# A change to a kernel

A Trainium2 kernel in raw Bass. Each change is traced through the code before it is run; then its result is given, and at the end why.

## The inputs

The reference program's inputs, by name, type and shape:

~~~text
L0_attn_x: float32 [2, 1024, 256]
L0_attn_Wq: float32 [256, 256]
L0_attn_Wk: float32 [256, 256]
L0_attn_Wv: float32 [256, 256]
L0_attn_Wo: float32 [256, 256]
L0_ffn_w_gate_up: float32 [2048, 256]
L0_ffn_w_down: float32 [256, 1024]
L1_attn_Wq: float32 [2048, 256]
L1_attn_Wk: float32 [512, 256]
L1_attn_Wv: float32 [512, 256]
L1_attn_Wo: float32 [256, 2048]
L1_attn_Wkc: float32 [32, 128]
L1_attn_Wgslc: float32 [16, 256]
L1_attn_Wgswa: float32 [16, 256]
L1_ffn_w_gate: float32 [1024, 256]
L1_ffn_w_up: float32 [1024, 256]
L1_ffn_w_down: float32 [256, 1024]
L2_attn_W_in: float32 [256, 4640]
L2_attn_b_in: float32 [4640]
L2_attn_conv_w: float32 [2560, 4]
L2_attn_conv_b: float32 [2560]
L2_attn_A_log: float32 [32]
L2_attn_D_param: float32 [32]
L2_attn_dt_bias: float32 [32]
L2_attn_norm_w: float32 [2048]
L2_attn_W_out: float32 [2048, 256]
L2_attn_b_out: float32 [256]
L2_attn_mup_vector: float32 [4640]
L2_ffn_w1: float32 [704, 256]
L2_ffn_w2: float32 [704, 256]
L2_ffn_w3: float32 [256, 704]
L3_attn_Ws: float32 [256, 32]
L3_attn_Wa: float32 [256, 32]
L3_attn_Wo: float32 [256, 256]
L3_attn_bo: float32 [256]
L3_ffn_router_w: float32 [256, 16]
L3_ffn_W1: float32 [16, 256, 512]
L3_ffn_W2: float32 [16, 512, 256]
~~~

## The kernel

This version passes the check below. Parts that the changes do not touch are left out, as marked.

~~~python
import numpy as np
from contextlib import ExitStack
import concourse.bass as bass
from concourse import mybir
F32 = mybir.dt.float32
U32 = mybir.dt.uint32
I32 = mybir.dt.int32
F32R = mybir.dt.float32r
ALU = mybir.AluOpType
ACT = mybir.ActivationFunctionType
AX = mybir.AxisListType
T = 2048
NT = 16
D = 256
NEG = -1.0e30
X0, XNT0, CONST0, WA0, WF0, WK0, EX0, END = 0, 4096, 8192, 9216, 22224, 28672, 52000, 53200
# ... lines 17 to 19 left out
class Signal:
    def __init__(self, sem, base):
        self.sem, self.base = sem, base
class Waits:
    def __init__(self, engine):
        self.engine, self.had = engine, {}
    def wait_ge(self, signal, n):
        n = n + signal.base if n > 0 else 0
        if n > self.had.get(signal.sem.name, 0):
            self.had[signal.sem.name] = n
            self.engine.wait_ge(signal.sem, n)
class Slots:
    def __init__(self, n):
        self.n, self.at, self.freed = n, -1, [None] * n
    def take(self, name, count):
        self.at = (self.at + 1) % self.n
        before, self.freed[self.at] = self.freed[self.at], (name, count)
        return self.at, before
class Order:
    def __init__(self):
        self.steps, self.count, self.no = [], {}, {}
    def add(self, *step):
        n = self.count.get(step[0], 0)
        self.count[step[0]] = n + 1
        self.no[step] = n
        self.steps.append(step)
class Tally:
    def __init__(self):
        self.n, self.at = 0, {}
    def add(self, *key):
        self.n += 1
        self.at[key] = self.n
class Net:
    def __init__(self, nc, ctx, ins, outs):
        self.nc, self.ctx, self.ins, self.outs = nc, ctx, ins, outs
# ... lines 55 to 60 left out
        self.PS = ctx.enter_context(nc.psum_tensor("ps", [128, 8, 512], F32))
# ... lines 62 to 64 left out
        self.X = self.sb(X0, 16, 256)
        self.XNT = self.sb(XNT0, 2, 2048)
# ... lines 67 to 69 left out
        self.eps = self.sb(CONST0 + 384, 1)
        self.misc = CONST0 + 400
    def flag(self, name, total):
        if name not in self.sems:
            self.sems[name] = self.ctx.enter_context(self.nc.semaphore(name))
            self.made[name] = 0
        base = self.made[name]
        self.made[name] += total
        return Signal(self.sems[name], base)
# ... lines 79 to 91 left out
    def sb(self, at, *shape):
        if at >= R0:
            return self.view(self.back, at - R0, shape)
        return self.view(self.front, at, shape)
# ... lines 96 to 100 left out
    def dve(self, e, w):
        pass
# ... lines 103 to 106 left out
class Barrier(Stage):
    def __init__(self, net):
        self.all = net.flag("all_done", 4)
    def pe(self, e, w):
        e.drain().then_inc(self.all.sem, 1)
        w.wait_ge(self.all, 4)
    def act(self, e, w):
        e.drain().then_inc(self.all.sem, 1)
        w.wait_ge(self.all, 4)
    def dve(self, e, w):
        e.drain().then_inc(self.all.sem, 1)
        w.wait_ge(self.all, 4)
    def pool(self, e, w):
        e.drain().then_inc(self.all.sem, 1)
        w.wait_ge(self.all, 4)
    def sp(self, e, w):
        w.wait_ge(self.all, 4)
# ... lines 124 to 130 stand in the diff
        w.wait_ge(self.const, 2)
    def act(self, e, w):
# ... lines 133 to 139 stand in the diff
        e.memset(k.eps, 1e-5)
        e.memset(k.ident, 0.0).then_inc(self.blank.sem, 1)
        e.memset(k.mask, 0.0).then_inc(self.blank.sem, 1)
        w.wait_ge(self.blank, 2)
        e.affine_select(out=k.ident, in_=k.ident, compare_op=ALU.not_equal, fill=1.0, base=0, pattern=[[-1, 128]],
                        channel_multiplier=1).then_inc(self.const.sem, 1)
        e.affine_select(out=k.mask, in_=k.mask, compare_op=ALU.is_ge, fill=NEG, base=0, pattern=[[-1, 128]],
# ... lines 147 to 153 stand in the diff
        self.total = 16 * (len(pairs) + more)
        self.arrived = net.flag(name, self.total)
    def sp(self, e, w):
# ... lines 157 to 178 stand in the diff
            for c in range(2):
# ... lines 180 to 211 stand in the diff
        self.tmp = [net.sb(work + 512 * i, 512) for i in range(3)]
        self.H = [net.sb(work + 1536 + 4096 * i, 8, 512) for i in range(2)]
        self.order = Order()
        for tt in range(5):
            if tt < 4:
                for f in range(8):
                    self.order.add("up", tt, f)
            if tt > 0:
                for i in (0, 2):
                    self.order.add("down", tt - 1, i)
        self.g = net.flag("f_gate", 32)
        self.u = net.flag("f_up", 32)
        self.s = net.flag("f_silu", 32)
        self.m = net.flag("f_mul", 32)
        self.d = net.flag("f_down", 8)
        self.x = net.flag("f_added", 8)
    def pe(self, e, w):
        PS, XNT = self.net.PS, self.net.XNT
        w.wait_ge(self.load.arrived, self.load.total)
        for step in self.order.steps:
# ... lines 232 to 260 left out
    def dve(self, e, w):
        X, PS = self.net.X, self.net.PS
        for step in self.order.steps:
            n = self.order.no[step]
            if step[0] == "up":
                _, tt, f = step
                w.wait_ge(self.s, n + 1)
                w.wait_ge(self.u, n + 1)
                w.wait_ge(self.d, 2 * (tt - 1))
                e.tensor_tensor(self.H[tt % 2][:, f, :], self.tmp[n % 3], PS[:, 2 + n % 2, :],
                                ALU.mult).then_inc(self.m.sem, 1)
            else:
                _, tt, i = step
                x = X[:, tt * 4 + i:tt * 4 + i + 2, :]
                w.wait_ge(self.d, n + 1)
                e.tensor_tensor(x, x, PS[:, 4 + n % 4, :].rearrange("p (a b) -> p a b", a=2),
                                ALU.add).then_inc(self.x.sem, 1)
class Heads(Stage):
    def __init__(self, net, gates):
        self.net, self.gates = net, gates
        self.units = [(b, g, qt) for b in range(2) for g in range(4) for qt in range(8)]
        order = self.order = Order()
# ... lines 283 to 355 left out
        sb = net.sb
# ... lines 357 to 359 left out
        work = WK0 + (13568 if gates else 13312)
# ... lines 361 to 372 left out
        i, before = self.bank[key]
# ... lines 374 to 417 left out
    def dve_score(self, e, w, n, h):
# ... lines 419 to 425 left out
        e.tensor_reduce(st[:, 0, h:h + 1], s[:, :nk], AX.X, ALU.max, negate=True).then_inc(self.mx.sem, 1)
    def dve_end(self, e, w, n, h):
# ... lines 428 to 430 left out
        e.reciprocal(st[:, 2, h:h + 1], st[:, 1, h:h + 1]).then_inc(self.rc.sem, 1)
# ... lines 432 to 448 left out
    def dve_out(self, e, w, step):
        _, group, i = step
        m = self.order.no[step]
        x = self.net.X[:, (group // 4) * 8 + i:(group // 4) * 8 + i + 2, :]
        w.wait_ge(self.ou, m + 1)
        e.tensor_tensor(x, x, self.net.PS[:, 4 + self.bank[step][0], :].rearrange("p (a b) -> p a b", a=2),
                        ALU.add).then_inc(self.ox.sem, 1)
class Zeros0(Stage):
# ... lines 457 to 468 stand in the diff
        e.memset(h.M.bitcast(F32), 0.0)
        e.tensor_copy(h.identr, net.ident)
        e.tensor_copy(h.maskr, net.mask)
        for i in range(4):
# ... lines 473 to 479 stand in the diff
        sb, sbr = net.sb, net.sbr
# ... lines 481 to 490 left out
        self.V = sb(WA0 + 10240, 8, 288)
        self.rc = sb(WA0 + 12544, 4, 4)
        self.low = [sb(WF0 + 4096 + 1024 * i, 1024) for i in range(2)]
        self.nm = [sb(net.misc + 32 * i, 2, 4, 4) for i in range(2)]
        at = WK0
        self.QS = net.view(net.rounded, at - R0, (8, 1024)).rearrange("p (s h) t -> p s h t", s=2)
        self.KS = net.view(net.rounded, at + 8192 - R0, (8, 1024)).rearrange("p (s h) t -> p s h t", s=2)
        self.high = [sbr(at + 16384 + 1024 * i, 1024) for i in range(2)]
        self.M = sbr(at + 18432, 4, 4, 32)
        self.identr, self.maskr = (sbr(at + 18944 + 128 * i, 128) for i in range(2))
        self.work = at + 19200
        self.PT = [sb(at + 19200 + 2048 * i, 4, 512) for i in range(2)]
        self.load = Load(net, "w_attn", [(self.W[0][0], "l0_wq"), (self.W[0][1], "l0_wqs"), (self.W[1][0], "l0_wk"),
                                         (self.W[1][1], "l0_wks"), (self.Wv, "l0_wv"), (self.Wo, "l0_wo"),
                                         (self.Tc, "l0_tc"), (self.Ts, "l0_ts")])
    def plan(self, net, ffn):
        self.ffn = ffn
        order = self.order = Order()
        units = self.units = [(b, G, z, q) for b in range(2) for G in range(2) for z, q in ((0, 0), (0, 1), (1, 1), (1, 0))]
        def merge(*lists):
            at = [((i + 0.5) / len(l) * r, n, i) for n, (l, r) in enumerate(lists) for i in range(len(l))]
            for _, n, i in sorted(at):
                order.add(*lists[n][0][i])
        def proj(k):
# ... lines 515 to 520 stand in the diff
            for j in range(self.blocks(u)):
                out += [("s2", u, j, 0)] + [("pv", u, j - 1)] * (j > 0) + [("s2", u, j, 1)]
            return out + [("pv", u, j), ("o", u)]
        def outs(b):
# ... lines 525 to 534 stand in the diff
            if u == 8:
                for i in range(8):
                    order.add("v", 1, i)
            lists = [(second(u), 1)]
            if u < 15:
                lists.append((first(u + 1), 0.85))
            if u == 8:
# ... lines 542 to 551 stand in the diff
        order.add("ot", 15)
        for s in outs(1):
            order.add(*s)
        p, a, d, g = Tally(), Tally(), Tally(), Tally()
        self.pn, self.an, self.dn, self.gn = p.at, a.at, d.at, g.at
        ring = Slots(3)
        self.slot = {}
        for step in order.steps:
            kind = step[0]
            if kind == "proj":
# ... lines 562 to 591 left out
            elif kind == "s2":
                p.add(*step)
                a.add(*step)
                if self.cut(*step[1:3]) is not None:
# ... lines 596 to 599 left out
                a.add(*step)
        self.products = net.flag("a_products", p.n)
# ... lines 602 to 608 stand in the diff
    def cut(self, u, j):
        c = j - 4 * self.units[u][3]
# ... lines 611 to 613 left out
    def take(self, w, key):
        i, before = self.slot[key]
        if before:
            if "a" in before[0]:
                w.wait_ge(self.activations, self.an[before[1]])
            if "d" in before[0]:
                w.wait_ge(self.results, self.dn[before[1]])
# ... lines 621 to 629 stand in the diff
        net, PS, XNT, P = self.net, self.net.PS, self.net.XNT, self.products
        w.wait_ge(self.load.arrived, self.load.total)
        w.wait_ge(self.scaled, 2)
        for step in self.order.steps:
            kind = step[0]
            if kind == "proj":
                _, k, x, tt = step
                tok = slice(k // 2 * 1024 + tt * 512, k // 2 * 1024 + tt * 512 + 512)
                c = slice(k % 2 * 128, k % 2 * 128 + 128)
# ... lines 639 to 643 left out
            elif kind == "v":
                _, b, i = step
                o = self.take(w, step)
                tok = slice(b * 1024 + i * 128, b * 1024 + i * 128 + 128)
                for j in range(2):
                    t = e.matmul(o[:, 0:256], XNT[:, j, tok], self.Wv[:, j, :], start=(j == 0), stop=(j == 1))
                t.then_inc(P.sem, 1)
            elif kind == "s1":
# ... lines 652 to 654 left out
                n = min(512, nk - 512 * r)
                last = 512 * r + n == nk
# ... lines 657 to 663 stand in the diff
                    t = e.matmul(o[:, n - 128:n], self.identr, self.maskr, start=False, stop=True, skip_group_check=True)
                t.then_inc(P.sem, 1)
            elif kind == "mt":
# ... lines 667 to 673 left out
            elif kind == "s2":
# ... lines 675 to 678 left out
                if j > 0:
                    w.wait_ge(self.activations, self.an["s2", u, j - 1, a])
                elif u > 0:
                    w.wait_ge(self.activations, self.an["s2", u - 1, self.blocks(u - 1) - 1, a])
                w.wait_ge(self.activations, self.an["mt", u])
                w.wait_ge(self.results, self.dn["mt", u])
# ... lines 685 to 688 left out
            elif kind == "pv":
# ... lines 690 to 692 left out
                if self.cut(u, j) is None:
                    w.wait_ge(self.activations, self.an["s2", u, j, 1])
                else:
                    w.wait_ge(self.pooled, self.gn["s2", u, j, 1])
                w.wait_ge(self.activations, self.an["v", b, 7])
                if u > 0:
                    w.wait_ge(self.activations, self.an["o", u - 1])
# ... lines 700 to 704 left out
            elif kind == "ot":
                u = step[1]
                o = self.take(w, step)
                w.wait_ge(self.activations, self.an["o", u])
# ... lines 709 to 720 left out
            elif kind == "out":
                _, b, i = step
                o = self.take(w, step)
                w.wait_ge(self.activations, self.an["at", b, i])
# ... lines 725 to 729 left out
    def act(self, e, w):
        PS, A = self.net.PS, self.activations
        w.wait_ge(self.load.arrived, self.load.total)
        for i in range(2):
            e.activation(self.W[0][i], self.W[0][i], ACT.Copy, scale=0.25).then_inc(self.scaled.sem, 1)
        for step in self.order.steps:
            kind = step[0]
# ... lines 737 to 745 stand in the diff
                if b > 0:
                    w.wait_ge(self.products, self.pn[self.last("pv", 7)])
                e.activation(self.V[:, i, 0:272].rearrange("p (h c) -> p h c", h=16)[:, :, 0:16],
                             self.bank(step)[:, 0:256].rearrange("p (h d) -> p h d", h=16), ACT.Copy).then_inc(A.sem, 1)
            elif kind == "mt":
                u = step[1]
                q = self.units[u][3]
                w.wait_ge(self.products, self.pn[step])
                for h in range(2):
                    t = e.activation(self.QS[32 * h:32 * h + 2, u // 2 % 2, h, q * 512:q * 512 + 512],
                                     self.bank(step)[32 * h:32 * h + 2, :], ACT.Copy)
                t.then_inc(A.sem, 1)
            elif kind == "s2":
                _, u, j, a = step
                c = self.begin(u, j)
                w.wait_ge(self.products, self.pn[step])
                if j > 1:
                    w.wait_ge(self.products, self.pn["pv", u, j - 2])
                elif u > 0:
                    w.wait_ge(self.products, self.pn["pv", u - 1, self.blocks(u - 1) - 2 + j])
                e.activation(self.PT[j % 2][:, 2 * a:2 * a + 2, c:512], PS[:, 2 * a:2 * a + 2, c:512],
                             ACT.Exp).then_inc(A.sem, 1)
            elif kind == "o":
                u = step[1]
                w.wait_ge(self.products, self.pn[self.last("pv", u)])
                if u > 1:
                    w.wait_ge(self.products, self.pn["ot", u - 2])
                e.activation(self.Os[u % 2], PS[:, 4, :], ACT.Copy).then_inc(A.sem, 1)
            elif kind == "at":
                _, b, i = step
                w.wait_ge(self.products, self.pn[step])
                if (b, i) != (0, 0):
                    w.wait_ge(self.products, self.pn[("out", b, i - 2) if i else ("out", 0, 6)])
                e.activation(self.aT.rearrange("p j k c -> p (j k c)"), self.bank(step), ACT.Copy).then_inc(A.sem, 1)
    def dve(self, e, w):
        D, X = self.results, self.net.X
        w.wait_ge(self.load.arrived, self.load.total)
        for step in self.order.steps:
            kind = step[0]
            if kind == "proj":
                _, k, x, tt = step
                o = slice(tt * 512, tt * 512 + 512)
                w.wait_ge(self.products, self.pn[step + (0,)])
# ... lines 789 to 805 left out
            elif kind == "max":
# ... lines 807 to 813 left out
                if u > 0:
                    w.wait_ge(self.products, self.pn["mt", u - 1])
                e.tensor_copy(self.M[:, :, :, 0], nm[:, 0]).then_inc(D.sem, 1)
                w.wait_ge(D, self.dn["high", u])
                e.tensor_tensor(self.M[:, :, :, 1], nm[:, 0], self.M[:, :, :, 0], ALU.subtract).then_inc(D.sem, 1)
            elif kind == "mt":
                u = step[1]
                q = self.units[u][3]
                w.wait_ge(self.products, self.pn[step])
# ... lines 823 to 826 left out
            elif kind == "ot":
# ... lines 828 to 830 left out
                w.wait_ge(self.products, self.pn[step])
                if u > 0:
                    w.wait_ge(D, self.dn["ot", u - 1])
                e.reciprocal(self.rc, o[:, :, :, 16]).then_inc(D.sem, 1)
                w.wait_ge(D, self.dn["recip", u])
                if b > 0:
                    w.wait_ge(self.products, self.pn["at", 0, 6])
# ... lines 838 to 841 left out
            elif kind == "out":
                _, b, i = step
                x = X[:, b * 8 + i:b * 8 + i + 2, :]
                w.wait_ge(self.products, self.pn[step])
                e.tensor_tensor(x, x, self.bank(step).rearrange("p (a b) -> p a b", a=2), ALU.add).then_inc(D.sem, 1)
    def pool(self, e, w):
        G = self.pooled
        for step in self.order.steps:
            kind = step[0]
            if kind == "proj":
                _, k, x, tt = step
                o = slice(tt * 512, tt * 512 + 512)
# ... lines 854 to 861 stand in the diff
                c = self.cut(u, j)
                p = self.PT[j % 2][:, 2 * a:2 * a + 2, c:c + 128]
# ... lines 864 to 887 stand in the diff
class Heads1(Heads):
    def __init__(self, net):
        sb = net.sb
        self.Wq = sb(WA0, 2, 2048)
        self.Wk, self.Wv = sb(WA0 + 4096, 2, 512), sb(WA0 + 5120, 2, 512)
        self.Wo = sb(WA0 + 6144, 16, 256)
        self.Tc, self.Ts = sb(WA0 + 10240, 1024), sb(WA0 + 11264, 1024)
        self.Wg = sb(WA0 + 12288, 2, 32)
        self.tmp = [sb(EX0 + 512 * i, 512) for i in range(2)]
        self.V = sb(WK0 + 5120, 8, 512)
        self.G = sb(WK0 + 13312, 16, 16)
        self.sg = sb(WK0 + 13568, 16, 32)
        self.scale = float(np.float32(1.0) / np.sqrt(np.float32(128.0)))
        self.load = Load(net, "w_attn", [(self.Wq, "l1_wq"), (self.Wk, "l1_wk"), (self.Wv, "l1_wv"),
                                         (self.Wo, "l1_wo"), (self.Tc, "l1_tc"), (self.Ts, "l1_ts"),
                                         (self.Wg, "l1_wg")])
    def plan(self, net):
        Heads.__init__(self, net, True)
    def pe(self, e, w):
        net, PS, XNT = self.net, self.net.PS, self.net.XNT
        w.wait_ge(self.load.arrived, self.load.total)
# ... lines 909 to 914 left out
        for step in self.order.steps:
# ... lines 916 to 964 left out
        PS = self.net.PS
# ... lines 966 to 970 left out
        for step in self.order.steps:
# ... lines 972 to 991 left out
        PS = self.net.PS
        w.wait_ge(self.sig, 16)
        e.tensor_tensor(self.G, self.sg[:, :, 0:16], self.sg[:, :, 16:32], ALU.add).then_inc(self.gate.sem, 1)
        for step in self.order.steps:
# ... lines 996 to 1019 left out
        for step in self.order.steps:
# ... lines 1021 to 1034 left out
class Clear(Stage):
    def __init__(self, net):
        self.net = net
        self.zero = net.sb(CONST0 + 784, 128)
        self.blank = net.flag("clear_blank", 1)
        self.done = net.flag("clear_done", 16)
# ... lines 1041 to 1046 left out
class Mamba(Stage):
    def __init__(self, net):
        self.net = net
        sb, m = net.sb, net.misc
# ... lines 1051 to 1082 left out
        self.load = Load(net, "w_attn", [(self.Win, "l2_win"), (self.Wout, "l2_wout"), (self.vec, "l2_vec"),
                                         (self.dv, "l2_dt"), (self.bout, "l2_bout")])
class MambaBias(Stage):
    def __init__(self, net, mem):
        self.net, self.mem = net, mem
        self.read = net.flag("b_read", 1)
    def dve(self, e, w):
        m = self.mem
        w.wait_ge(m.load.arrived, m.load.total)
        e.tensor_tensor(m.bm, m.bin, m.mup, ALU.mult)
        e.drain().then_inc(self.read.sem, 1)
    def pool(self, e, w):
        net, m = self.net, self.mem
# ... lines 1096 to 1101 left out
class MambaSteps(Stage):
    def __init__(self, net, mem):
        self.net, self.m = net, mem
        s = net.flag
        self.mm = s("d_mm", 1)
        self.lin = s("d_lin", 5)
        self.exp = s("d_exp", 2)
        self.chain = s("d_chain", 24)
        self.a_in = s("d_a_in", 1)
        self.a = s("d_a", 1)
        self.turned = s("d_turned", 4)
        self.r = s("d_rows", 4)
        self.prod = s("d_products", 17)
        self.high = s("d_high", 4)
    def pe(self, e, w):
        net, m = self.net, self.m
# ... lines 1118 to 1131 left out
        net, m = self.net, self.m
# ... lines 1133 to 1144 left out
        net, m = self.net, self.m
# ... lines 1146 to 1205 left out
class MambaScan(Stage):
    def __init__(self, net, mem):
        self.net, self.m = net, mem
        order = self.order = Order()
# ... lines 1210 to 1225 left out
        for n, (b, g, c4) in enumerate(halves):
# ... lines 1227 to 1237 left out
            lists = [(main(n), 1)]
# ... lines 1239 to 1247 left out
        self.pn, self.an, self.dn, self.gn = p.at, a.at, d.at, g.at
        ring_a, ring_b = Slots(2), Slots(3)
        self.slot = {}
        for step in order.steps:
# ... lines 1252 to 1299 left out
        self.products = net.flag("m_products", p.n)
        self.activations = net.flag("m_activations", a.n)
        self.results = net.flag("m_dve_results", d.n)
        self.pooled = net.flag("m_pool_results", g.n)
        self.crep = [net.flag("m_crep%d" % i, 64 * 16) for i in range(2)]
        self.w12 = net.flag("w_ffn", 16)
    A, B, S, Y = (0, 1), (2, 3, 4), 7, (5, 6)
# ... lines 1307 to 1313 left out
        i, before = self.slot[key]
# ... lines 1315 to 1323 left out
    def pe(self, e, w):
        net, m, P = self.net, self.m, self.products
        ident, XNT = net.ident, net.XNT
        S = net.PS[:, self.S, 0:256].rearrange("p (c d) -> p c d", c=4)
        for step in self.order.steps:
# ... lines 1329 to 1432 left out
    def act(self, e, w):
        net, m, A = self.net, self.m, self.activations
        for step in self.order.steps:
            kind = step[0]
            if kind == "raw":
# ... lines 1438 to 1442 left out
                for tt in range(2):
                    w.wait_ge(self.products, self.pn[step + (tt,)])
                    e.activation(m.RAW[:, i % 2, 3 + tt * 512:3 + tt * 512 + 512], self.bank(step + (tt,), self.A),
                                 ACT.Identity, scale=m.mup[:, tile:tile + 1],
                                 bias=m.bm[:, tile:tile + 1]).then_inc(A.sem, 1)
# ... lines 1448 to 1458 left out
            elif kind == "gate":
# ... lines 1460 to 1464 left out
                e.activation(m.Z[s], self.bank(step, self.A), ACT.Silu, scale=m.mup[:, tile:tile + 1],
                             bias=m.bm[:, tile:tile + 1]).then_inc(A.sem, 1)
# ... lines 1467 to 1477 left out
        net, m, D = self.net, self.m, self.results
        S = net.PS[:, self.S, 0:256].rearrange("p (c d) -> p c d", c=4)
        for step in self.order.steps:
# ... lines 1481 to 1575 left out
        net, m, G = self.net, self.m, self.pooled
        for step in self.order.steps:
# ... lines 1578 to 1616 left out
        for step in self.order.steps:
# ... lines 1618 to 1631 left out
class Quantize(Stage):
    def __init__(self, net, mem, scan):
        self.net, self.m, self.scan = net, mem, scan
        self.XH, self.XL = net.sbr(R0, 2, 2048), net.sbr(R0 + 4096, 2, 2048)
        self.Q12 = net.sbr(R0 + 8192, 2, 1408)
        self.Q3 = net.sbr(R0 + 11008, 6, 256)
        self.st = net.sb(WA0, 8)
        self.w3 = net.flag("w_ffn3", 16)
        self.high = net.flag("q_high", 8)
        self.sum = net.flag("q_sum", 3)
        self.all = net.flag("q_all", 3)
        self.gam = net.flag("q_gamma", 3)
        self.thr = net.flag("q_half", 6)
        self.low = net.flag("q_low", 3)
# ... lines 1646 to 1657 left out
        net, m, st = self.net, self.m, self.st
# ... lines 1659 to 1683 left out
class Ternary(Stage):
    def __init__(self, net, q, work=WA0):
        self.net, self.q = net, q
        self.tmp = [net.sb(work + 512 * i, 512) for i in range(3)]
        self.prod = [net.sb(work + 1536 + 512 * i, 512) for i in range(3)]
        self.H = [net.sbr(R0 + 12544 + 6144 * i, 2, 6, 512) for i in range(2)]
        self.order = Order()
        for tt in range(5):
            if tt < 4:
                for f in range(6):
                    self.order.add("up", tt, f)
            if tt > 0:
                for i in (0, 2):
                    self.order.add("down", tt - 1, i)
        s = net.flag
        self.g, self.u, self.s, self.m = s("t_gate", 24), s("t_up", 24), s("t_sig", 24), s("t_mul", 24)
        self.hi, self.lo = s("t_high", 24), s("t_low", 24)
        self.d, self.x = s("t_down", 8), s("t_added", 8)
# ... lines 1702 to 1705 left out
        PS, q = self.net.PS, self.q
        XP = (q.XH, q.XL)
        for step in self.order.steps:
# ... lines 1709 to 1745 left out
    def dve(self, e, w):
        X, PS = self.net.X, self.net.PS
        for step in self.order.steps:
            n = self.order.no[step]
            if step[0] == "up":
                r = self.rows(step[2])
                w.wait_ge(self.s, n + 1)
                w.wait_ge(self.u, n + 1)
                w.wait_ge(self.lo, n - 2)
                e.tensor_tensor(self.prod[n % 3][:r, :], self.tmp[n % 3][:r, :], PS[:r, 2 + n % 2, :],
                                ALU.mult).then_inc(self.m.sem, 1)
            else:
                _, tt, i = step
                x = X[:, tt * 4 + i:tt * 4 + i + 2, :]
                w.wait_ge(self.d, n + 1)
                e.tensor_tensor(x, x, PS[:, 4 + n % 4, :].rearrange("p (a b) -> p a b", a=2),
                                ALU.add).then_inc(self.x.sem, 1)
# ... lines 1763 to 1770 left out
class Memory3:
    def __init__(self, net):
        sb = net.sb
        P0 = WA0
        self.Wsa = sb(P0, 2, 64)
        self.Wo = sb(P0 + 128, 2, 256)
        self.bo = sb(P0 + 640, 256)
        self.Wr = sb(P0 + 896, 2, 16)
        self.XN = sb(P0 + 1024, 16, 256)
        self.QT, self.KT = sb(P0 + 5120, 1024), sb(P0 + 6144, 1024)
        self.AW = P0 + 7168
        self.MW = MW = self.AW + 3584
        self.PR = sb(MW + 4352, 16, 2)
        self.idx = sb(MW + 4384, 2, 16)
        self.tcol = sb(MW + 4416, SLOTS)
        assert MW + 4352 + 208 == EW0
        self.YT = sb(R0, 2, 16, 256)
        self.load = Load(net, "w_attn", [(self.Wsa, "l3_wsa"), (self.Wo, "l3_wo"), (self.bo, "l3_bo"),
                                         (self.Wr, "l3_wr")])
    def row(self, n, i):
        return bass.IndirectOffsetOnAxis(ap=self.idx[:, n, i:i + 1].bitcast(U32), axis=0)
class LoadExperts(Stage):
    def __init__(self, net, first, last, signal=None):
        self.net, self.first, self.last = net, first, last
        self.arrived = signal or net.flag("w_experts", 32 * 16)
        self.after = None
# ... lines 1797 to 1803 left out
class Bias3(Stage):
    def __init__(self, net, mem):
        self.net, self.m = net, mem
        self.read = net.flag("b_read", 1)
    def dve(self, e, w):
        e.drain().then_inc(self.read.sem, 1)
    def pool(self, e, w):
        X = self.net.X
# ... lines 1812 to 1815 left out
class Router(Stage):
    def __init__(self, net, mem, clear):
        self.net, self.m, self.clear = net, mem, clear
        MW, sb = mem.MW, net.sb
# ... lines 1820 to 1830 left out
        self.blank = s("r_blank", 1)
# ... lines 1832 to 1836 left out
        self.both = s("r_both", 1)
# ... lines 1838 to 1847 left out
        net, m = self.net, self.m
        PS = net.PS
# ... lines 1850 to 1862 left out
        both = self.tables[0].rearrange("p a b -> p (a b)")
# ... lines 1864 to 1866 left out
        m, PS = self.m, self.net.PS
# ... lines 1868 to 1877 left out
        net, m, c = self.net, self.m, self.chain
        PS = net.PS
# ... lines 1880 to 1951 left out
        for dst, step, n in ((self.io, 1, 16), (self.io128, 128, 16), (self.io47, 1, SLOTS)):
# ... lines 1953 to 1963 left out
class Attend3(Stage):
    def __init__(self, net, mem, router, b):
        self.net, self.m, self.router, self.b = net, mem, router, b
        order = self.order = Order()
# ... lines 1968 to 1999 left out
        net, m, PS = self.net, self.m, self.net.PS
        r = slice(32 * self.b, 32 * self.b + 32)
        w.wait_ge(self.router.qkd, 4)
        for step in self.order.steps:
# ... lines 2004 to 2038 left out
        PS = self.net.PS
        for step in self.order.steps:
# ... lines 2041 to 2058 left out
    def dve(self, e, w):
        net, m, PS, X = self.net, self.m, self.net.PS, self.net.X
        for step in self.order.steps:
# ... lines 2062 to 2105 left out
class Experts(Stage):
    def __init__(self, net, mem, router, weights):
        self.net, self.m, self.router, self.weights = net, mem, router, weights
        at = mem.MW
        self.G = [net.sb(at + 256 * i, 256) for i in range(3)]
        self.XT = [net.sbw(at + 768 + 256 * i, 256) for i in range(3)]
        self.H = [net.sb(at + 1536 + 512 * i, 512) for i in range(2)]
        self.HT = [net.sbw(at + 2560 + 512 * i, 512) for i in range(2)]
        self.Yb = [net.sb(at + 3584 + 256 * i, 256) for i in range(3)]
        s = net.flag
        self.xin = [s("e_in%d" % i, 16 * len(range(i, SLOTS, 3))) for i in range(3)]
        self.out = [s("e_out%d" % i, 16 * len(range(i, SLOTS, 3))) for i in range(3)]
        self.xp, self.xt, self.up, self.si = s("e_x_turned", SLOTS), s("e_xt", SLOTS), s("e_up", SLOTS), s("e_silu", SLOTS)
        self.hp, self.ht, self.dn, self.yc = s("e_h_turned", SLOTS), s("e_ht", SLOTS), s("e_down", SLOTS), s("e_y", SLOTS)
    def pe(self, e, w):
        net, m, PS = self.net, self.m, self.net.PS
# ... lines 2122 to 2159 left out
    def act(self, e, w):
        PS = self.net.PS
        for n in range(-1, SLOTS + 1):
# ... lines 2163 to 2168 left out
            if s >= 0:
                w.wait_ge(self.dn, s + 1)
                w.wait_ge(self.out[s % 3], 16 * (s // 3))
                e.activation(self.Yb[s % 3], PS[:, 6 + s % 2, 0:256], ACT.Copy).then_inc(self.yc.sem, 1)
    def dve(self, e, w):
        PS = self.net.PS
        for n in range(-2, SLOTS):
            s = n + 2
            if s < SLOTS:
                w.wait_ge(self.xp, s + 1)
                w.wait_ge(self.up, s - 2)
                e.tensor_copy(self.XT[s % 3], PS[:, s % 2, 0:256]).then_inc(self.xt.sem, 1)
            s = n
            if s >= 0:
                w.wait_ge(self.hp, s + 1)
                w.wait_ge(self.dn, s - 1)
                e.tensor_copy(self.HT[s % 2], PS[:, 4 + s % 2, :]).then_inc(self.ht.sem, 1)
# ... lines 2186 to 2199 left out
class Stored(Stage):
    def __init__(self, net, experts):
        self.x = experts
# ... lines 2203 to 2205 left out
class End(Stage):
    def __init__(self, net):
        self.net = net
        self.out = net.flag("out", 16)
    def sp(self, e, w):
# ... lines 2211 to 2221 stand in the diff
    h = Heads1(net)
    f = Load(net, "w_ffn", [(Wgu, "l1_wgu"), (Wd, "l1_wd")])
    out += [clear, h.load, f, Norm(net), Barrier(net)]
    h.plan(net)
    out += [h, Barrier(net), Ffn(net, Wgu, Wd, f), Barrier(net)]
    m = Mamba(net)
    out += [m.load, Norm(net), MambaBias(net, m), Barrier(net), MambaSteps(net, m), Barrier(net)]
    scan = MambaScan(net, m)
    q = Quantize(net, m, scan)
    out += [scan, Barrier(net), q, Barrier(net), Ternary(net, q), Barrier(net)]
# ... lines 2232 to 2274 left out
def rope(n, d):
    inv = (np.float32(1.0) / np.power(np.float32(10000.0), np.arange(d // 2, dtype=np.float32) / np.float32(d // 2)))
    ang = np.arange(n, dtype=np.float32)[:, None] * inv.astype(np.float32)[None, :]
    return np.cos(ang).T.astype(np.float32), np.sin(ang).T.astype(np.float32)
def layout(i):
# ... lines 2280 to 2282 left out
    turned = (h + np.concatenate([np.arange(8, 16), np.arange(8)])[None]).ravel()
# ... lines 2284 to 2325 left out
def kernel(**inputs):
# ... lines 2327 to 2331 left out
    ins = {k: nc.dram_tensor(k, v.shape, mybir.dt.from_np(v.dtype), kind="ExternalInput").ap()
           for k, v in arrays.items()}
    outs = {"out": nc.dram_tensor("out", (128, 16, 256), F32, kind="ExternalOutput").ap()}
# ... lines 2335 to 2337 left out
~~~

## The check

Each version is built for the chip and then run in the instruction-level simulator with its race detector on. The run must end, and the outputs must be finite and agree with the reference within bounds. A version can fail by a data race, a semaphore race, a deadlock, NaN or inf, wrong values, a read of memory that it has not written, or a refusal by the build. The simulator fills memory that was never written with NaN and refuses most reads of bytes that still belong to an earlier tile.

## Change 1, to the kernel above

~~~diff
--- before.py
+++ after.py
@@ -124,7 +124,7 @@
 class Begin(Stage):
     def __init__(self, net):
         self.net = net
-        self.x = net.flag("x_in", 16)
+        self.x = [net.flag("x_in%d" % g, 16) for g in range(4)]
         self.blank = net.flag("blank", 2)
         self.const = net.flag("consts", 2)
     def pe(self, e, w):
@@ -133,7 +133,6 @@
         w.wait_ge(self.const, 2)
     def dve(self, e, w):
         w.wait_ge(self.const, 2)
-        w.wait_ge(self.x, 16)
     def pool(self, e, w):
         k = self.net
         e.memset(k.ones, 1.0)
@@ -147,7 +146,9 @@
                         channel_multiplier=1).then_inc(self.const.sem, 1)
         w.wait_ge(self.const, 2)
     def sp(self, e, w):
-        e.dma_start(self.net.X, self.net.ins["x"]).then_inc(self.x.sem, 16)
+        for g in range(4):
+            x = slice(4 * g, 4 * g + 4)
+            e.dma_start(self.net.X[:, x, :], self.net.ins["x"][:, x, :]).then_inc(self.x[g].sem, 16)
 class Load(Stage):
     def __init__(self, net, name, pairs, more=0):
         self.net, self.pairs = net, pairs
@@ -157,22 +158,21 @@
         for dst, src in self.pairs:
             e.dma_start(dst, self.net.ins[src]).then_inc(self.arrived.sem, 16)
 class Norm(Stage):
-    def __init__(self, net, XN=None, work=WK0):
-        self.net, self.XN = net, XN
+    def __init__(self, net, XN=None, work=WK0, x=None):
+        self.net, self.XN, self.x = net, XN, x
         self.st = net.sb(work, 16, 6)
         self.mv = net.sb(work + 96, 16, 2)
         self.sd = net.sb(work + 128, 16)
-        self.tmp = [net.sb(work + 256 + 256 * i, 256) for i in range(4)]
+        self.tmp = [net.sb(work + 256 + 256 * i, 256) for i in range(8)]
         self.stat = net.flag("n_stat", 16)
         self.mean = net.flag("n_mean", 16)
-        self.root = net.flag("n_root", 1)
-        self.inv = net.flag("n_inv", 1)
+        self.root = net.flag("n_root", 4)
+        self.inv = net.flag("n_inv", 4)
         self.xn = net.flag("n_xn", 16)
         self.turned = net.flag("n_turned", 16)
-        self.out_a = net.flag("n_out_a", 4)
-        self.out_d = net.flag("n_out_d", 4)
+        self.out = net.flag("n_out", 4)
     def row(self, i):
-        return self.tmp[i % 4] if self.XN is None else self.XN[:, i, :]
+        return self.tmp[i % 8] if self.XN is None else self.XN[:, i, :]
     def pe(self, e, w):
         for i in range(NT):
             w.wait_ge(self.xn, i + 1)
@@ -180,32 +180,42 @@
                 o = self.net.PS[:, 2 * (i // 4) + c, (i % 4) * 128:(i % 4) * 128 + 128]
                 t = e.transpose(o, self.row(i)[:, c * 128:c * 128 + 128], self.net.ident)
             t.then_inc(self.turned.sem, 1)
+    def act_root(self, e, w, g):
+        w.wait_ge(self.mean, 4 * g + 4)
+        e.activation(self.sd[:, 4 * g:4 * g + 4], self.mv[:, 4 * g:4 * g + 4, 1], ACT.Sqrt,
+                     bias=self.net.eps).then_inc(self.root.sem, 1)
     def act(self, e, w):
-        w.wait_ge(self.mean, 16)
-        e.activation(self.sd, self.mv[:, :, 1], ACT.Sqrt, bias=self.net.eps).then_inc(self.root.sem, 1)
+        self.act_root(e, w, 0)
         for g in range(4):
+            if g < 3:
+                self.act_root(e, w, g + 1)
             w.wait_ge(self.turned, 4 * g + 4)
-            e.activation(self.net.XNT[:, 0, g * 512:g * 512 + 512], self.net.PS[:, 2 * g, :],
-                         ACT.Copy).then_inc(self.out_a.sem, 1)
-    def dve(self, e, w):
+            e.activation(self.net.XNT[:, :, g * 512:g * 512 + 512], self.net.PS[:, 2 * g:2 * g + 2, :],
+                         ACT.Copy).then_inc(self.out.sem, 1)
+    def dve_stats(self, e, w, g):
         X = self.net.X
-        for i in range(NT):
+        if self.x:
+            w.wait_ge(self.x[g], 16)
+        for i in range(4 * g, 4 * g + 4):
             e.bn_stats(self.st[:, i, :], X[:, i, :]).then_inc(self.stat.sem, 1)
+        for i in range(4 * g, 4 * g + 4):
             w.wait_ge(self.stat, i + 1)
             e.bn_aggr(self.mv[:, i, :], self.st[:, i, :]).then_inc(self.mean.sem, 1)
-        w.wait_ge(self.root, 1)
-        e.reciprocal(self.sd, self.sd).then_inc(self.inv.sem, 1)
-        w.wait_ge(self.inv, 1)
-        w.wait_ge(self.mean, 16)
+    def dve(self, e, w):
+        self.dve_stats(e, w, 0)
         for g in range(4):
+            if g < 3:
+                self.dve_stats(e, w, g + 1)
+            sd = self.sd[:, 4 * g:4 * g + 4]
+            w.wait_ge(self.root, g + 1)
+            e.reciprocal(sd, sd).then_inc(self.inv.sem, 1)
+            w.wait_ge(self.inv, g + 1)
+            w.wait_ge(self.mean, 4 * g + 4)
             for i in range(4 * g, 4 * g + 4):
                 if self.XN is None:
-                    w.wait_ge(self.turned, i - 3)
-                e.tensor_scalar(self.row(i), X[:, i, :], self.mv[:, i, 0:1], self.sd[:, i:i + 1], ALU.subtract,
-                                ALU.mult).then_inc(self.xn.sem, 1)
-            w.wait_ge(self.turned, 4 * g + 4)
-            e.tensor_copy(self.net.XNT[:, 1, g * 512:g * 512 + 512],
-                          self.net.PS[:, 2 * g + 1, :]).then_inc(self.out_d.sem, 1)
+                    w.wait_ge(self.turned, i - 7)
+                e.tensor_scalar(self.row(i), self.net.X[:, i, :], self.mv[:, i, 0:1], self.sd[:, i:i + 1],
+                                ALU.subtract, ALU.mult).then_inc(self.xn.sem, 1)
 class Ffn(Stage):
     def __init__(self, net, Wgu, Wd, load, work=WK0):
         self.net, self.Wgu, self.Wd, self.load = net, Wgu, Wd, load
@@ -457,12 +467,9 @@
     def __init__(self, net, heads):
         self.net, self.h = net, heads
         self.blank = net.flag("z_blank", 1)
-        self.done = net.flag("z_done", 1)
+        self.done = net.flag("z_done", 2)
     def dve(self, e, w):
         e.memset(self.h.KS.bitcast(F32), 0.0).then_inc(self.blank.sem, 1)
-        w.wait_ge(self.blank, 1)
-        for i in range(4):
-            e.memset(self.h.KS[32 * i:32 * i + 2, :, i, :].bitcast(F32), 1.0)
     def pool(self, e, w):
         net, h = self.net, self.h
         e.memset(h.V, 0.0)
@@ -473,7 +480,11 @@
             e.memset(h.QS[:, i // 2, 2 * (i % 2):2 * (i % 2) + 2, :].bitcast(F32), 0.0)
         e.drain().then_inc(self.done.sem, 1)
         w.wait_ge(self.done, 1)
-        e.memset(h.V[:, :, 0:272].rearrange("p j (h c) -> p j h c", h=16)[:, :, :, 16:17], 1.0)
+        e.memset(h.V[:, :, 0:272].rearrange("p j (h c) -> p j h c", h=16)[:, :, :, 16:17], 1.0).then_inc(self.done.sem, 1)
+        w.wait_ge(self.done, 2)
+        w.wait_ge(self.blank, 1)
+        for i in range(4):
+            e.memset(h.KS[32 * i:32 * i + 2, :, i, :].bitcast(F32), 1.0)
 class Heads0(Stage):
     def __init__(self, net):
         self.net = net
@@ -515,6 +526,8 @@
             return [("proj", k, x, tt) for x in range(2) for tt in range(2)]
         def first(u):
             q = units[u][3]
+            if u == 0:
+                return [("s1", u, t, 0, h) for h in range(4) for t in range(4)] + [("max", u), ("mt", u)]
             return [("s1", u, t, r, h) for t in range(4) for r in range(q + 1) for h in range(4)] + [("max", u), ("mt", u)]
         def second(u):
             out = []
@@ -525,10 +538,10 @@
             return [(kind, b, i) for i in (0, 2, 4, 6) for kind in ("at", "out")]
         for s in proj(0):
             order.add(*s)
+        for i in range(8):
+            order.add("v", 0, i)
         order.add("kq", 0)
         order.add("kq", 1)
-        for i in range(8):
-            order.add("v", 0, i)
         merge((first(0), 1))
         for u in range(16):
             k = u // 4
@@ -542,10 +555,10 @@
                 lists.append(([("ot", 7)] + outs(0), 1))
             elif u > 0:
                 lists.append(([("ot", u - 1)], 0.6))
-            if k < 3 and u % 4 in (1, 2):
-                lists.append((proj(k + 1)[2 * (u % 4) - 2:2 * (u % 4)], 0.9))
+            if k < 3 and u % 4 == 1:
+                lists.append((proj(k + 1), 0.9))
             merge(*lists)
-            if k < 3 and u % 4 == 2:
+            if k < 3 and u % 4 == 1:
                 order.add("kq", 2 * k + 2)
             if k < 3 and u % 4 == 3:
                 order.add("kq", 2 * k + 3)
@@ -602,7 +615,7 @@
         self.activations = net.flag("a_activations", a.n)
         self.results = net.flag("a_dve_results", d.n)
         self.pooled = net.flag("a_pool_results", g.n)
-        self.moved = [net.flag("a_set%d" % i, 4 * 36 * 16) for i in range(2)]
+        self.moved = [[net.flag("a_set%d_%d" % (i, h), 4 * 9 * 16) for h in range(4)] for i in range(2)]
         self.scaled = net.flag("a_wq_scaled", 2)
     def blocks(self, u):
         return 4 * self.units[u][3] + 4
@@ -621,9 +634,13 @@
         return self.net.PS[:, 5 + i, :]
     def bank(self, key):
         return self.net.PS[:, 5 + self.slot[key][0], :]
-    def wait_set(self, w, u):
+    def wait_set(self, w, u, h):
         z = u // 2
-        w.wait_ge(self.moved[z % 2], 576 * (z // 2 + 1))
+        w.wait_ge(self.moved[z % 2][h], 144 * (z // 2 + 1))
+    def wait_moved(self, w, k):
+        for s in range(2):
+            for h in range(4):
+                w.wait_ge(self.moved[s][h], 144 * k)
     def last(self, kind, u):
         return (kind, u, self.blocks(u) - 1) + ((1,) if kind == "s2" else ())
     def pe(self, e, w):
@@ -657,7 +674,7 @@
                 s = u // 2 % 2
                 qt = slice((4 * q + t4) * 128, (4 * q + t4) * 128 + 128)
                 o = self.take(w, step)
-                self.wait_set(w, u)
+                self.wait_set(w, u, h)
                 t = e.matmul(o[:, 0:n], self.QS[:, s, h, qt], self.KS[:, s, h, 512 * r:512 * r + n], start=True,
                              stop=not last, skip_group_check=True)
                 if last:
@@ -737,9 +754,11 @@
             if kind == "proj":
                 _, k, x, tt = step
                 w.wait_ge(self.pooled, self.gn["turn", k, x, tt])
-                if k > 0:
-                    w.wait_ge(self.moved[1], 576 * k)
+                self.wait_moved(w, k)
                 e.activation(self.high[x][:, tt * 512:tt * 512 + 512], self.ra[tt], ACT.Copy).then_inc(A.sem, 1)
+            elif step == ("kq", 0):
+                for h in (1, 3):
+                    self.move(e, w, 0, h)
             elif kind == "v":
                 _, b, i = step
                 w.wait_ge(self.products, self.pn[step])
@@ -854,8 +873,7 @@
                 w.wait_ge(self.results, self.dn[step + (1,)])
                 e.tensor_tensor(self.ra[tt], self.ra[tt], self.rb, ALU.add).then_inc(G.sem, 1)
                 w.wait_ge(self.activations, self.an[step])
-                if k > 0:
-                    w.wait_ge(self.moved[1], 576 * k)
+                self.wait_moved(w, k)
                 e.tensor_tensor(self.low[x][:, o], self.ra[tt], self.high[x][:, o], ALU.subtract).then_inc(G.sem, 1)
             elif kind == "s2" and self.cut(*step[1:3]) is not None:
                 _, u, j, a = step
@@ -864,24 +882,25 @@
                 w.wait_ge(self.activations, self.an[step])
                 e.affine_select(out=p, in_=p, compare_op=ALU.is_ge, fill=0.0, base=0, pattern=[[0, 2], [1, 128]],
                                 channel_multiplier=-1).then_inc(G.sem, 1)
+    def move(self, e, w, z, h):
+        k, s = z // 2, z % 2
+        w.wait_ge(self.pooled, self.gn["proj", k, 1, 1])
+        w.wait_ge(self.activations, self.an["proj", k, 1, 1])
+        if z > 1:
+            w.wait_ge(self.products, self.pn[self.last("s2", 2 * z - 3)])
+        f = slice(16 * (4 * s + h), 16 * (4 * s + h) + 16)
+        q, k = (x[:, s, h, :].bitcast(F32) for x in (self.QS, self.KS))
+        high = [x.bitcast(F32) for x in self.high]
+        for i in range(4):
+            r = slice((64 if h < 2 else 0) + 16 * i, (64 if h < 2 else 0) + 16 * i + 16)
+            e.dma_start(q[r, :], (high[0], self.low[0])[i // 2][f, :]).then_inc(self.moved[s][h].sem, 16)
+            e.dma_start(k[r, :], (high[1], self.low[1])[i % 2][f, :]).then_inc(self.moved[s][h].sem, 16)
+        e.dma_start(q[32 * h:32 * h + 2, :], q[32 * h + 2:32 * h + 4, :]).then_inc(self.moved[s][h].sem, 16)
     def sp(self, e, w):
         for step in self.order.steps:
             if step[0] == "kq":
-                z = step[1]
-                k, s = z // 2, z % 2
-                w.wait_ge(self.pooled, self.gn["proj", k, 1, 1])
-                w.wait_ge(self.activations, self.an["proj", k, 1, 1])
-                if z > 1:
-                    w.wait_ge(self.products, self.pn[self.last("s2", 2 * z - 3)])
-                for h in range(4):
-                    f = slice(16 * (4 * s + h), 16 * (4 * s + h) + 16)
-                    q, k = (x[:, s, h, :].bitcast(F32) for x in (self.QS, self.KS))
-                    high = [x.bitcast(F32) for x in self.high]
-                    for i in range(4):
-                        r = slice((64 if h < 2 else 0) + 16 * i, (64 if h < 2 else 0) + 16 * i + 16)
-                        e.dma_start(q[r, :], (high[0], self.low[0])[i // 2][f, :]).then_inc(self.moved[s].sem, 16)
-                        e.dma_start(k[r, :], (high[1], self.low[1])[i % 2][f, :]).then_inc(self.moved[s].sem, 16)
-                    e.dma_start(q[32 * h:32 * h + 2, :], q[32 * h + 2:32 * h + 4, :]).then_inc(self.moved[s].sem, 16)
+                for h in (0, 2) if step[1] == 0 else range(4):
+                    self.move(e, w, step[1], h)
             elif step == ("ot", 13):
                 w.wait_ge(self.results, self.dn["proj", 3, 1, 1, 1])
                 e.dma_start(self.Wd, self.net.ins["l0_wd"]).then_inc(self.ffn.arrived.sem, 16)
@@ -2211,11 +2230,12 @@
         e.dma_start(self.net.outs["out"], self.net.X).then_inc(self.out.sem, 16)
         w.wait_ge(self.out, 16)
 def stages(net):
-    out = [Begin(net)]
+    start = Begin(net)
+    out = [start]
     h = Heads0(net)
     Wgu, Wd = net.sb(WF0, 2, 2048), net.sb(WF0 + 4096, 8, 256)
     f = Load(net, "w_ffn", [(Wgu, "l0_wgu")], 1)
-    out += [h.load, f, Zeros0(net, h), Norm(net, work=h.work), Barrier(net)]
+    out += [h.load, f, Zeros0(net, h), Norm(net, work=h.work, x=start.x), Barrier(net)]
     h.plan(net, f)
     out += [h, Barrier(net), Ffn(net, Wgu, h.Wd, f), Barrier(net)]
     clear = Clear(net)
~~~

### Trace

1. Hunks in order.
- `Begin`: `x` becomes four flags `x_in0..3` of 16; DVE's `wait_ge(self.x, 16)` goes; the X load becomes four DMAs.
- `Norm.__init__`: `tmp` grows to 8 tiles; `root` and `inv` total 4; `out_a`/`out_d` become `out`.
- `Norm.act`/`dve`: statistics, Sqrt and reciprocal run per group g; ACT copies banks 2g and 2g+1; DVE's copy goes; the reuse wait becomes `i - 7`.
- `Zeros0`: the KS 1.0 memsets move from DVE to Pool; `done` totals 2.
- `first(0)`: h outermost.
- `v` steps before `kq` 0 and 1.
- All of `proj(k + 1)` merges at `u % 4 == 1`, then `kq 2k+2`.
- `moved` becomes 2×4 flags of 576; `wait_set(w, u, h)`, `wait_moved`.
- ACT and Pool `proj` call `wait_moved`; ACT issues `move` for h = 1, 3 at `("kq", 0)`.
- `move` is split from `sp`; `stages` passes `start.x`.

2. X arrival. `dve_stats` waits `self.x[g]` ≥ 16 before `bn_stats` of rows 4g..4g+3. Each DMA has its own semaphore. `tensor_scalar` on group g comes after `dve_stats(g)` on DVE, so the wait covers it. Later `Norm` stages have `x=None` and follow barriers.

3. Norm space. `h.work = at + 19200` = 47872; `tmp` ends at 47872 + 256 + 2048 = 50176, below EX0 = 52000. That range lies inside `PT` (47872 to 51968), which is used after the barrier. `Zeros0` writes `identr`/`maskr`, ending at 28672 + 19200 = 47872: no overlap. With `work=WK0` the end is 30976. Loads beside it go to WA0 and WF0, and `Wd` ends at 22224 + 4096 + 2048 = 28368. The layer-2 layout and the layer-3 lines of `stages` are left out.

4. Norm progress.
- DVE issues stats 0 and 1, then waits `root` ≥ 1. ACT `act_root(0)` needs `mean` ≥ 4: met.
- ACT `act_root(1)` needs `mean` ≥ 8, already issued, then waits `turned` ≥ 4, which rows 0..3 supply.
- At g = 1, DVE issues stats 2 before waiting `root` ≥ 2, which feeds `act_root(2)` (`mean` ≥ 12).
- `act_root(3)` follows ACT's wait on `turned` ≥ 8; rows 4..7 do not need `root` 4. No cycle forms.
- Row 8 reuses `tmp[0]` and waits `turned` ≥ 1; row 15 reuses `tmp[7]` and waits ≥ 8. For i ≤ 7, `Waits` turns the count into 0.
- Same-engine chains carry waits: `stat` ≥ i+1, `inv` ≥ g+1, `mean` ≥ 4g+4.

5. Norm PSUM. ACT reads `PS[:, 2 * g:2 * g + 2, :]` after `turned` ≥ 4g+4, while PE moves on to banks 2g+2 and 2g+3. Both operands are [128, 2, 512]. The s2 step already reads `PS[:, 2 * a:2 * a + 2, c:512]` in one activation, and the Trainium skill's "Advanced Engine Details and Errata" says trn2 can read several banks in one instruction. The removed DVE copy took only its `turned` wait with it; the barrier's drains cover XNT.

6. `Zeros0`. Pool waits `blank` ≥ 1, incremented by DVE's KS zeroing, before writing 1.0 at partitions 0, 32, 64, 96. The destination is SBUF, legal for Pool. `done` gets 1 from the drain and 1 from the V memset, total 2. The barrier's Pool drain ends the last memsets.

7. `moved` counts. One `move` is 4×2+1 = 9 DMAs, or 144. Set s serves z = s, s+2, s+4, s+6, giving 4×144 = 576 = `4 * 9 * 16`. `wait_set` for u = 0, 5, 15 asks 144, 288, 576. Can a later batch fill an earlier count? `move(z)` waits on `an["proj", k, 1, 1]`, and ACT's `proj` k passed `wait_moved(w, k)` at 144k on all eight flags. Every earlier batch is then complete. At `("kq", 0)`, ACT feeds flags [0][1] and [0][3], SP feeds [0][0] and [0][2]; each flag has one issuer per batch.

8. Does the `mt` step still find every head moved? It writes `QS[32 * h:32 * h + 2, ...]`, the rows the ninth DMA writes. Each `first(u)` has s1 steps for all four h, each after `wait_set(w, u, h)`, and PE issues `mt` after them. ACT waits on `pn["mt", u]`, so the chain is whole. `first(0)` has q = 0 and holds the same 16 keys as before, reordered; the tally lines and DVE's s1 lines are left out.

9. ACT's `move`. It waits `gn["proj", 0, 1, 1]`; that Pool subtract needs `an[step]`, issued earlier on ACT. It also waits on its own `proj` result. A plain DMA from ACT with both sides F32 is legal. The local rebinding of `k` happens after its last use as an index.

10. Early `kq 2k+2`. For k = 0, z = 2 overwrites set 0 and waits on `last("s2", 1)`. Set 0 belongs to units 0 and 1; their s1 steps sit in iterations ≤ 0 and `second(1)` ends in iteration 1. For z = 4 it is unit 5, for z = 6 unit 9, each matching `u % 4 == 1`. The `mt` writes of unit 1 precede its s2 (`an["mt", u]`, `dn["mt", u]`). The first consumer is `first(4)` in iteration 3. `kq 3` waits on `last("s2", 3)` unchanged.

11. `proj(k + 1)` in iteration 4k+1 waits for `kq 2k` and `kq 2k+1`. The latter is added after iteration 4k−1, earlier in the order, and waits only on earlier steps. No deadlock follows. The new wait also covers set 0, which the old one omitted.

12. Does `low` meet the FFN weights? `low` starts at WF0 + 4096, past `Wgu`. The `l0_wd` DMA at `("ot", 13)` waits on `dn["proj", 3, 1, 1, 1]`. Earlier projections only meet that sooner; the address of `h.Wd` is left out.

13. Four `proj` steps in one iteration. `high[x]` columns are disjoint per step. `ra[tt]` is reused by x = 1 two steps after x = 0, and `rb` by every step; the DVE waits guarding them (lines 789 to 805) are left out. `proj(0)` already runs all four back to back in this order. The ring of three banks is computed from the order by `Slots`, and `take` waits on the prior reader, so banks 5 to 7 follow the new order, including `v` before `kq`, which takes no bank.

14. SP order. `kq 0` and `kq 1` wait only on projection results. `kq 4` follows iteration 5, `kq 5` iteration 7, `kq 6` iteration 9, `kq 7` iteration 11, all before `("ot", 13)`. Each waits on steps earlier in the common order.

15. Weighing. No printed line shows an unordered access, a miscounted flag or a cycle. Net semaphore growth is 3 + 6 − 1 = 8. The riskiest new access is the earlier overwrite of set 0 by `kq 2k+2`, closed by `w.wait_ge(self.products, self.pn[self.last("s2", 2 * z - 3)])`. Next is the per-head `moved` count, closed by `wait_moved`. The residual risk lies in the unprinted s1 and `max` handling under the reordered `first(0)` and in the enlarged `tmp` in later layers. The forecast is a pass.

Verdict before the run: it passes the check (chance of passing: 77 in 100).

### Result

The version passed the check. It also gave the right result on a Trainium2 chip.

## Why change 1 passed

A near version failed with a data race:

~~~text
RaceCondition: Serialization hazard (Pool instruction with Q7 core 2 writing SBUF partitions 32-47 then Pool instruction with Q7 core 0 writing SBUF partitions 32-47): the earlier instruction is Pool instruction #20 and engine Pool is only synchronized with Pool instructions through #19 when the current instruction issues; two Q7 cores both reading, or both writing, the same 16 SBUF partitions at the same time can corrupt data and hang the Pool engine (seen on trn2 hardware). Make the Pool engine wait for the earlier instruction's completion before it issues the current one.
Earlier instruction:
[cut]
~~~

From that version to this one:

~~~diff
--- before.py
+++ after.py
@@ -468,5 +468,5 @@
         self.net, self.h = net, heads
         self.blank = net.flag("z_blank", 1)
-        self.done = net.flag("z_done", 1)
+        self.done = net.flag("z_done", 2)
     def dve(self, e, w):
         e.memset(self.h.KS.bitcast(F32), 0.0).then_inc(self.blank.sem, 1)
@@ -481,5 +481,6 @@
         e.drain().then_inc(self.done.sem, 1)
         w.wait_ge(self.done, 1)
-        e.memset(h.V[:, :, 0:272].rearrange("p j (h c) -> p j h c", h=16)[:, :, :, 16:17], 1.0)
+        e.memset(h.V[:, :, 0:272].rearrange("p j (h c) -> p j h c", h=16)[:, :, :, 16:17], 1.0).then_inc(self.done.sem, 1)
+        w.wait_ge(self.done, 2)
         w.wait_ge(self.blank, 1)
         for i in range(4):
~~~

The weakest spot is the tail of `Zeros0.pool`, where the change moves the four `KS` memsets of 1.0 from DVE to Pool, directly behind the memset of the ones column of `h.V`.

The V memset covers all 128 partitions, so core 2 writes partitions 32-47. The `KS` memset for i = 1 writes `h.KS[32 * i:32 * i + 2, ...]`, partitions 32 and 33. Cores are counted from the operand's start partition, so core 0 does that write.

The deciding rule comes from the message: two Q7 cores writing the same 16 partitions at once can corrupt data and hang Pool, so the later instruction must wait for the earlier one's completion. The group of partitions counts, although `V` and `KS` share no bytes. The Trainium skill's "GPSIMD Engine Reference" agrees that consecutive Pool instructions are no barrier between cores.

In the near version Pool is synchronized only through #19, likely the point of `w.wait_ge(self.done, 1)`. Between that wait and the `KS` memset for i = 1, only the V memset has core 2 writing partitions 32-47, so it is #20, and `w.wait_ge(self.blank, 1)` orders only DVE's zeroing. The passing version adds `.then_inc(self.done.sem, 1)` and `w.wait_ge(self.done, 2)`, with `z_done` totalling 2. The `KS` memsets themselves fall in four different groups: 0-15, 32-47, 64-79, 96-111. The near version on a chip: not run.

The trace in hindsight. Steps 4, 7 and 10 carried the forecast, and their counts recount: 9 DMAs × 16 = 144, 4 × 144 = 576, and units 1, 5, 9 for z = 2, 4, 6. Step 6 counted `done` to 2 but never asked what `w.wait_ge(self.done, 2)` protects, so it missed the hazard between Q7 cores, and step 15 ranked other accesses as riskiest. Steps 3, 8, 12 and 13 rested on left-out lines. The pass and the right result on the chip settle the doubts about the reordered `first(0)`, the larger `tmp` and the reuse of `ra` and `rb`, for the runs made.

To carry over. When a write is moved onto Pool, compare its start partition with the Pool writes before it. If a different Q7 core, counted from the operand's start partition, reaches the same 16 partitions, check that a wait on the earlier instruction's completion stands between them, even where the tensors differ.
